# A change to a kernel

A Trainium2 kernel in raw Bass for eight cores. Each change is traced through the code before it is run; then its result is given, and at the end why.

## The inputs

From the reference program:

~~~python
kernel_name = 'mk_flamingo_gated_d1_seqx_r2_7ab65c'
~~~

The reference program's inputs, by name, type and shape, before any split over the cores:

~~~text
x: float32 [4, 1024, 512]
ctx_1024: float32 [4, 2048, 512]
mask_BxS2_ik0: int32 [4, 2048]
g_xattn: float32 [1]
g_ffn: float32 [1]
L0_xattn_Wq: float32 [512, 512]
L0_xattn_bq: float32 [512]
L0_xattn_Wk: float32 [512, 512]
L0_xattn_bk: float32 [512]
L0_xattn_Wv: float32 [512, 512]
L0_xattn_bv: float32 [512]
L0_ffn_m1: float32 [512, 64]
L0_ffn_m2: float32 [64, 32, 64]
L0_ffn_mb: float32 [32, 64]
L0_ffn_w1: float32 [512, 32, 64]
L0_ffn_w2: float32 [64, 32, 512]
L0_ffn_b2: float32 [512]
~~~

## The kernel

This version passes the check below. Parts that the changes do not touch are left out, as marked.

~~~python
from collections import namedtuple
from contextlib import ExitStack
from math import prod
import concourse.bass as bass
from concourse import mybir
F32 = mybir.dt.float32
F16 = mybir.dt.float16
I32 = mybir.dt.int32
ACT = mybir.ActivationFunctionType
ALU = mybir.AluOpType
AX_X = mybir.AxisListType.X
P = 128
B, SQ, SKV, D, H = 4, 1024, 2048, 512, 16
CORES = 8
W = D // H
SCALE = float(W) ** -0.5
MASKED = 10000.0
EPS = 1e-5
D1, D2 = 32, 64
DFF = D1 * D2
DL = 64
KT = D // P
FT = DFF // P
N = 512
BANKS = 8
HG = P // W
GROUPS = H // HG
CC = SKV // N
JT = SKV // P
ST = N // P
HALF = KT // 2
LN_STEPS = 10
HI0, HI1, LO, MASK_ROW, ONE_ROW, ROWS = 0, W, 2 * W, 3 * W, 3 * W + 1, 3 * W + 2
# ... lines 34 to 57 left out
AT_STAGE = {1: 0, 0: 8192, 2: 16384}
AT_W = {"k": 24576, "v": 32768, "q": 40960}
AT_SPILL, AT_PAIR_H, AT_PAIR_L = 49152, 57344, 65536
AT_OUT_H, AT_MASK, AT_ONES = 73728, 86016, 90112
AT_PROBS = {(0, 0): AT_STAGE[1], (0, 1): AT_W["k"], (1, 0): AT_W["v"], (1, 1): AT_PAIR_H}
AT_SUMS = (AT_PAIR_L, AT_OUT_H)
def norm_statistics(dve, n, moments, stats, small, step):
    base = LN_STEPS * n
    var_eps, root, inv, tmp, rstd = (small[:, k, :] for k in range(5))
    total, gap, mean = (moments[:, k, :] for k in range(3))
    dve.wait_ge(step, base + 1)
    dve.tensor_tensor(total, stats[:, :, 1], stats[:, :, 4], ALU.add)
    dve.tensor_tensor(gap, stats[:, :, 1], stats[:, :, 4], ALU.subtract)
    dve.tensor_tensor(tmp, stats[:, :, 2], stats[:, :, 5], ALU.add).then_inc(step, 1)
    dve.wait_ge(step, base + 2)
    dve.tensor_scalar(mean, total, 0.5, None, ALU.mult)
    dve.tensor_tensor(inv, gap, gap, ALU.mult)
    dve.tensor_scalar(rstd, tmp, 1.0 / D, EPS, ALU.mult, ALU.add).then_inc(step, 1)
    dve.wait_ge(step, base + 3)
    dve.scalar_tensor_tensor(var_eps, inv, 0.25, rstd, ALU.mult, ALU.add).then_inc(step, 1)
def norm_scale(dve, n, small, sqrt_done, step, unit=1.0):
    base = LN_STEPS * n
    var_eps, root, inv, tmp, rstd = (small[:, k, :] for k in range(5))
    dve.wait_ge(sqrt_done, n + 1)
    dve.reciprocal(inv, root).then_inc(step, 1)
    dve.wait_ge(step, base + 5)
    dve.tensor_tensor(tmp, inv, inv, ALU.mult).then_inc(step, 1)
    dve.wait_ge(step, base + 6)
    dve.tensor_tensor(rstd, tmp, var_eps, ALU.mult).then_inc(step, 1)
    dve.wait_ge(step, base + 7)
    dve.tensor_scalar(tmp, rstd, -0.5 * unit, 1.5 * unit, ALU.mult, ALU.add).then_inc(step, 1)
    dve.wait_ge(step, base + 8)
    dve.tensor_tensor(rstd, inv, tmp, ALU.mult).then_inc(step, 1)
# ... lines 91 to 93 left out
def pair_product(pe, out, left, right, tiles=range(KT), start=True, stop=True):
    for k in tiles:
        (lh, ll), (rh, rl) = left(k), right(k)
        pe.matmul(out, lh, rh, start=start and k == tiles[0], stop=False)
        pe.matmul(out, lh, rl, start=False, stop=False)
        last = pe.matmul(out, ll, rh, start=False, stop=stop and k == tiles[-1])
    return last
def project(nc, ctx, arena, ident, banks, x, ctxT, mask, WqT, WkT, WvT, bq, bk, stacks, V, maxima, neg_max, shift, shift_loaded, w1, w2,
            w_spilled, spill_stored, g_attn, g_ffn, gate):
    K, Q = stacks
# ... lines 104 to 110 left out
    STEPS = [("K", 0, m) for m in range(GROUPS)] + [("T", 0, k) for k in range(KT)]
# ... lines 112 to 119 left out
    SPILLS = 2 * KT * DFF // SPILL_COLS
# ... lines 121 to 130 left out
    def sb(name, shape, dt):
        return ctx.enter_context(nc.sbuf_tensor(name, shape, dt))
    def sem(name):
        return ctx.enter_context(nc.semaphore("p_" + name))
    stage = [carve(arena, AT_STAGE[i], (KT, N), F32) for i in range(STAGES)]
    w_pair = {n: carve(arena, AT_W[n], (2, KT, D), F16) for n in "kvq"}
    w_h, w_l = ({n: w_pair[n][:, i] for n in "kvq"} for i in range(2))
    pair_h = carve(arena, AT_PAIR_H, (2, KT, N), F16)
    pair_l = carve(arena, AT_PAIR_L, (2, KT, N), F16)
# ... lines 140 to 142 left out
    spill_pair = carve(arena, AT_SPILL, (2, KT, D), F16)
    bq_f = sb("bq_f", [P, KT], F32)
    bq_s = sb("bq_s", [P, KT], F32)
    bk_f = sb("bk_f", [P, KT], F32)
    ones_h = carve(arena, AT_ONES, (N,), F16)[0:H * CC]
    mask_b = carve(arena, AT_MASK, (SKV,), F16)
    stats = sb("stats", [P, ST, 6], F32)
    moments = sb("moments", [P, 3, ST], F32)
    small = sb("small", [P, 5, ST], F32)
# ... lines 152 to 190 left out
    def spill_out(n):
        pair, half = (w_pair["q"], spill_pair)[n % OUT_RING // 2], n % 2
        return pair[:, :, half * HALF:(half + 1) * HALF, :]
    def part(tensor, half):
        return tensor[:, half * HALF:(half + 1) * HALF, :]
# ... lines 196 to 208 left out
    def sync(sp):
        srcs = {"k": WkT, "v": WvT, "q": WqT}
        def load(name, halves=range(2)):
            n = load_of[name]
            for half in halves:
                to = part(stage[n % STAGES], half)
                if name == "x":
                    src = x[half * HALF * P:(half + 1) * HALF * P, :].rearrange("(s p) d -> p s d", p=P)
                elif name[0] == "c":
                    c = int(name[1])
                    src = ctxT[half * HALF * P:(half + 1) * HALF * P, c * N:(c + 1) * N].rearrange(
                        "(k p) t -> p k t", p=P)
                else:
                    src = srcs[name][half * HALF * P:(half + 1) * HALF * P, :].rearrange("(k p) o -> p k o", p=P)
                sp.dma_start(to, src).then_inc(loaded[n % STAGES][half], 16)
        def store(out, kind, c):
# ... lines 225 to 227 left out
            def rows(at, src, stored):
                for h in range(HG):
                    to = out[at:at + W, h, c] if kind == "K" else out[at:at + W, :, h, :]
                    sp.dma_start(to, src[h * W:(h + 1) * W]).then_inc(stored[f"{kind}{c}"], 16)
# ... lines 232 to 245 left out
        for n, g in enumerate((g_attn, g_ffn)):
            sp.dma_start(gate[:, 0, n:n + 1], g.partition_broadcast(P)).then_inc(gates_loaded, 16)
        sp.wait_ge(bank_filled, number("T", 0, KT - 1) + 1)
# ... lines 249 to 257 left out
        sp.dma_start(Q[MASK_ROW:MASK_ROW + 1].rearrange("o g h t -> o (g h t)"), ones_h[0:H, :]).then_inc(rows_stored, 16)
# ... lines 259 to 265 left out
    def gpsimd(pool):
        pool.memset(ident[:], 0.0).then_inc(ident_zero, 1)
        pool.wait_ge(ident_zero, 1)
        pool.affine_select(out=ident[:], in_=ident[:], compare_op=ALU.not_equal, fill=1.0, base=0,
# ... lines 270 to 272 left out
        def split_lo_of(name):
            for half in range(2):
                pool.wait_ge(split_hi, hi_number(name, half) + 1)
                pool.tensor_tensor(part(split_to(name, pair_l, w_l), half), part(source(name), half),
                                   part(split_to(name, pair_h, w_h), half), ALU.subtract
# ... lines 278 to 286 left out
        def spill_split(n):
            pool.wait_ge(spill_hi, n + 1)
            to = spill_out(n)
            pool.tensor_tensor(to[:, 1], spill_place(n), to[:, 0], ALU.subtract).then_inc(spill_lo, 1)
# ... lines 291 to 306 left out
    def scalar(act):
        def split(name, halves=range(2)):
# ... lines 309 to 314 left out
            for half in halves:
                wait_loaded(act, name, half)
                act.activation(part(split_to(name, pair_h, w_h), half), part(source(name), half), ACT.Copy
                               ).then_inc(split_hi, 1)
        def leave(n):
# ... lines 320 to 326 left out
            if kind == "V":
# ... lines 328 to 332 left out
                act.activation(V[:, c * ST + at, :], bank, ACT.Copy).then_inc(values_out, 1)
# ... lines 334 to 340 left out
            else:
                ins = act.activation(pair_h[:, PAIR["x"], at, :], bank, ACT.Copy)
            ins.then_inc(hi_done, 1)
        def spill_hi_of(n):
# ... lines 345 to 347 left out
            act.activation(spill_out(n)[:, 0], spill_place(n), ACT.Copy).then_inc(spill_hi, 1)
# ... lines 349 to 352 left out
        for n, (kind, c, at) in enumerate(STEPS):
# ... lines 354 to 358 left out
            if (kind, at) == ("T", KT - 1):
# ... lines 360 to 366 left out
            if (kind, c, at) == ("K", 2, 0):
                act.wait_ge(gates_loaded, 16 * 2)
                act.activation(gate[:, 1, :], gate[:, 0, :], ACT.Tanh)
            if n in SPILL_STEPS:
                spill_hi_of(SPILL_STEPS.index(n))
    def vector(dve):
        def weight_lo(name, halves=range(2)):
            for half in halves:
                dve.wait_ge(split_hi, hi_number(name, half) + 1)
                dve.tensor_tensor(part(split_to(name, pair_l, w_l), half), part(source(name), half),
                                  part(split_to(name, pair_h, w_h), half), ALU.subtract).then_inc(split_lo[name], 1)
        def leave(n):
# ... lines 379 to 382 left out
            if kind in "KQ" and at == 0:
                before = lo_buffer(kind, c)[1]
                if before is not None:
                    dve.wait_ge(before, LOWS)
            dve.wait_ge(hi_done, LOS[n] + 1)
            if kind == "T":
                ins = dve.tensor_tensor(pair_l[:, PAIR["x"], at, :], bank, pair_h[:, PAIR["x"], at, :], ALU.subtract)
            else:
                bias = bk_f if kind == "K" else bq_s
                ins = dve.scalar_tensor_tensor(out_l[:, lo_buffer(kind, c)[0], at, :], bank, bias[:, at:at + 1],
                                               out_h[:, hi_buffer(kind, c), at, :], ALU.add, ALU.subtract)
            ins.then_inc(lo_done, 1)
        def maximum(i, h):
# ... lines 396 to 399 left out
            dve.tensor_tensor_reduce(out=bank, in0=bank, in1=mask_b[:, c * N:(c + 1) * N], scale=1.0, scalar=LOWEST,
                                     op0=ALU.add, op1=ALU.max, accum_out=maxima[:, g, column:column + 1]
# ... lines 402 to 410 left out
        def norm_rows():
            rows = source("x")
            for s in range(ST):
                wait_loaded(dve, "x", s // HALF)
# ... lines 415 to 419 left out
            for s in range(ST):
                last = dve.tensor_scalar(rows[:, s, :], rows[:, s, :], moments[:, 2, s:s + 1], small[:, 4, s:s + 1],
                                         ALU.subtract, ALU.mult)
# ... lines 423 to 428 left out
        dve.tensor_scalar(bq_s[:], bq_f[:], SCALE, None, ALU.mult).then_inc(bias_ready, 1)
        for n, (kind, c, at) in enumerate(STEPS):
            if n > 0:
                leave(n - 1)
            if (kind, at) == ("Q", 1):
                dve.wait_ge(spread_loaded, 16)
                dve.tensor_scalar(mask_b[:], mask_spread, MASKED, -MASKED, ALU.mult, ALU.add).then_inc(spread_ready, 1)
# ... lines 436 to 445 left out
    def tensor(pe):
        def weight(name, cols):
            return lambda k: (w_h[name][:, k, cols], w_l[name][:, k, cols])
        def moving(name, cols=slice(0, N)):
            return lambda k: (pair_h[:, PAIR[name], k, cols], pair_l[:, PAIR[name], k, cols])
# ... lines 451 to 455 left out
        def step(n):
            kind, c, at = STEPS[n]
            bank = bank_of(n)
            cols = slice(at * P, (at + 1) * P)
            if kind == "T":
# ... lines 461 to 463 left out
                for s in range(ST):
                    last = pe.transpose(bank[:, s * P:(s + 1) * P], source("x")[:, s, cols], ident[:])
# ... lines 466 to 470 left out
            left, right = {"K": (weight("k", cols), moving(f"c{c}")),
                           "V": (moving(f"c{c}", cols), weight("v", slice(0, D)))}[kind]
            for k in range(KT):
                if kind == "K" and at == 0 and k % HALF == 0:
                    pe.wait_ge(split_lo[f"c{c}"], k // HALF + 1)
                last = pair_product(pe, bank, left, right, [k], start=(k == 0), stop=(k == KT - 1))
                if k == KT - 1:
# ... lines 478 to 482 left out
        def queries():
            def products(w, lo, last):
                for m in range(GROUPS):
                    n = number("Q", 0, m)
                    cols = slice(m * P, (m + 1) * P)
                    if w is w_h and not lo:
                        pe.wait_ge(lo_done, LOS[number("K", 0, m)] + 1)
                    for k in range(KT):
# ... lines 491 to 493 left out
                        ins = pe.matmul(bank_of(n), w["q"][:, k, cols], x[:, PAIR["x"], k, :],
                                        start=(w is w_h and not lo and k == 0), stop=(last and k == KT - 1))
# ... lines 496 to 502 left out
        def first_keys():
            groups = [slice(m * P, (m + 1) * P) for m in range(GROUPS)]
            def products(w, pair, half, start=False):
                for m, cols in enumerate(groups):
                    for k in range(half * HALF, (half + 1) * HALF):
                        pe.matmul(banks[:, m, :], w["k"][:, k, cols], pair[:, PAIR["c0"], k, :],
# ... lines 509 to 517 left out
            for m, cols in enumerate(groups):
                pair_product(pe, banks[:, m, :], weight("k", cols), moving("c0"), range(HALF, KT), start=False
                             ).then_inc(bank_filled, 1)
        def maxima_set(i):
# ... lines 522 to 527 left out
            for h in range(HG):
# ... lines 529 to 532 left out
                rows = slice(h * W, (h + 1) * W)
# ... lines 534 to 537 left out
        def turn():
            pe.wait_ge(neg_max_ready, 1)
            pe.wait_ge(set_free, HG * (TURN_STEP - FIRST_SET - 1) + 1)
            pe.transpose(banks[:, RING, 0:P], neg_max[:], ident[:]).then_inc(turn_filled, 1)
# ... lines 542 to 551 left out
def attend(nc, ctx, arena, before, ident, banks, x, bv, stacks, V, maxima, neg_max, shift, shift_loaded, w_spilled, spill_stored,
           x_f, heads, den, gate, w1_h, w1_l, w2_h, w2_l, m1, m2, mb, m1_f, m1_h, m1_l, m2_f, m2_1, m2_2, m1_ready, m2_ready, bias_ready):
    K, Q = stacks
    PAIRS = JT // 2
    UNITS = GROUPS * PAIRS
    QUADS = UNITS // 2
    QUADS_OF = PAIRS // 2
    SCORES = 2 * HG
    SCORE_RING, SLOT_RING, SUM_BANK, O_BANK, DEN_BANK = 3, 2, 5, 6, 7
    SLOT_BANK = SCORE_RING
    LAST_RING = SCORE_RING + 1
    LAST_SCORE = SCORES * PAIRS * (GROUPS - 1)
    assert LAST_SCORE % SCORE_RING == 0
    SPREAD = PAIRS * (GROUPS - 1) - 1
    EVEN = len(LATER) - 1
    items_of = [list(range(EVEN * u // SPREAD, EVEN * (u + 1) // SPREAD)) if u < SPREAD else [] for u in range(UNITS)]
    items_of[SPREAD] = [EVEN]
    SHARE_AT, VALUES_AT = (2, 5), 2
# ... lines 570 to 575 stand in the diff
    def sums_before(quad):
        return 3 * quad - (quad == QUADS)
    def pool_heads(g):
        return HG - 1 if g < GROUPS - 1 else HG // 2
    def sum_banks(g):
        return banks[:, SUM_BANK + 1 - (HG - pool_heads(g)):SUM_BANK + 1, :]
    def sb(name, shape, dt):
        return ctx.enter_context(nc.sbuf_tensor(name, shape, dt))
    def sem(name):
        return ctx.enter_context(nc.semaphore("a_" + name))
    probs = {at: carve(arena, AT_PROBS[at], (HG, N), F32) for at in AT_PROBS}
    quad_sum = [carve(arena, at, (HG, N), F32) for at in AT_SUMS]
    selector = carve(arena, AT_ONES, (GROUPS, W), F32)
    bv_f = carve(arena, AT_MASK + 2048, (D,), F32)
    mb_f = sb("mb_f", [P, DFF // P], F32)
    mb_h = sb("mb_h", [P, 2, DFF // P], F16)
    warm = sb("warm", [P, 1], F32)
    m1_loaded = sem("m1_loaded")
# ... lines 594 to 597 left out
    m1_hi = sem("m1_hi")
    m2_zeros = sem("m2_zeros")
    m2_hi = sem("m2_hi")
    zeros_ready = sem("selector_zeros")
# ... lines 602 to 610 left out
    pv_done = sem("pv_done")
    pool_summed = sem("pool_summed")
    dve_summed = sem("dve_summed")
    sum_copied = sem("sum_copied")
# ... lines 615 to 620 left out
    def sync(sp):
# ... lines 622 to 624 left out
        def load_weight(to, part, w, groups_done):
            if groups_done > 0:
                sp.wait_ge(exp_done, SCORES * PAIRS * groups_done)
            pieces, _, _, cols = w_spilled.shape
            to = to.rearrange("p k (m f) c -> p (k m) f c", f=cols // N)
            for f in range(cols // N):
# ... lines 631 to 633 left out
        sp.wait_ge(before["rows_stored"], before["rows"])
        sp.wait_ge(before["set_free"], HG * len(SETS))
        for name in ("Q0", "K3"):
            sp.wait_ge(before["high_stored"][name], before["highs"])
# ... lines 638 to 640 left out
        sp.dma_start(x_f[:], x.rearrange("(s p) d -> p s d", p=P)).then_inc(x_loaded, 16)
        for at in (0, DL):
            sp.dma_start(m1_f[:, :, at:at + DL], m1.rearrange("(k p) l -> p k l", p=P)).then_inc(m1_loaded, 16)
        load_weight(w1_l, 1, 0, 0)
        load_shift(1)
        load_weight(w1_h, 0, 0, 1)
# ... lines 647 to 659 left out
    def gpsimd(pool):
        pool.wait_ge(before["bank_filled"], before["steps"])
        pool.wait_ge(before["set_free"], HG * len(SETS))
        for name in ("K2", "K3"):
            pool.wait_ge(before["high_stored"][name], before["highs"])
        for quad in range(QUADS):
            total, own = quad_sum[quad % 2], pool_heads(quad // QUADS_OF)
            if quad >= 2:
                pool.wait_ge(den_done, quad - 1)
            pool.wait_ge(exp_done, SCORES * (2 * quad + 1))
            pool.tensor_tensor(total[:, 0:own], probs[0, 0][:, 0:own], probs[0, 1][:, 0:own], ALU.add
                               ).then_inc(pool_summed, 1)
            pool.wait_ge(exp_done, SCORES * (2 * quad + 1) + HG)
            pool.wait_ge(pool_summed, 3 * quad + 1)
            pool.tensor_tensor(total[:, 0:own], total[:, 0:own], probs[1, 0][:, 0:own], ALU.add
                               ).then_inc(pool_summed, 1)
            if quad < QUADS - 1:
                pool.wait_ge(exp_done, SCORES * (2 * quad + 2))
                pool.wait_ge(pool_summed, 3 * quad + 2)
                pool.tensor_tensor(total[:, 0:own], total[:, 0:own], probs[1, 1][:, 0:own], ALU.add
                                   ).then_inc(pool_summed, 1)
            if quad == RESIDUAL_AT[0] - 1:
                pool.wait_ge(bv_loaded, 16)
                pool.tensor_scalar(bv_f[:], bv_f[:], gate[:, 1, 0:1], None, ALU.mult).then_inc(bv_scaled, 1)
            if quad in RESIDUAL_AT:
                pool.wait_ge(x_loaded, 16)
# ... lines 686 to 691 stand in the diff
        pool.wait_ge(m2_hi, 1)
# ... lines 693 to 701 stand in the diff
            act.activation(heads[:, g, :], banks[:, O_BANK, :], ACT.Copy).then_inc(o_copied, 1)
        act.wait_ge(before["c3_split"], 2)
        for u in range(UNITS):
            quad = u // 2
            for q in range(SCORES):
                jj, h = divmod(q, HG)
                if h == 0 and u >= 2:
                    act.wait_ge(pv_done, 2 * (u - 2) + jj + 1)
                    act.wait_ge(pool_summed, 3 * (quad - 1) + (2 + jj if u % 2 else 1))
                    act.wait_ge(dve_summed, 2 * (u - 2) + jj + 1)
                act.wait_ge(scores_ready, SCORES * u + q + 1)
                act.activation(probs[u % 2, jj][:, h, :], banks[:, score_bank(SCORES * u + q), :], ACT.Exp
                               ).then_inc(exp_done, 1)
            if u == PAIRS:
                for stored in spill_stored:
                    act.wait_ge(stored, 16 * w_spilled.shape[0] // len(spill_stored))
            if u % PAIRS == 0 and u > 0:
                copy_o(u // PAIRS - 1)
# ... lines 720 to 729 stand in the diff
        act.activation(den[:], banks[:, DEN_BANK, :], ACT.Copy).then_inc(den_copied, 1)
    def vector(dve):
        def slot(n):
            kind, g = LATER[n][:2]
            bank = banks[:, SLOT_BANK + n % SLOT_RING, :]
            dve.wait_ge(slot_filled, n + 1)
            if kind == "turn":
                dve.tensor_copy(shift[:, g, :], bank[0:HG * ST, 0:P]).then_inc(slot_free, 1)
                return
            _, _, c, h, s = LATER[n]
            column = item_column(h, s, c)
            dve.tensor_reduce(maxima[:, g, column:column + 1], bank, AX_X, ALU.max).then_inc(slot_free, 1)
            if LATER[n] == chunk_items(g, CC - 1)[-1]:
                dve.wait_ge(slot_free, n + 1)
                dve.tensor_reduce(neg_max[:, 0:HG * ST], maxima[:, g, :].rearrange("p (r c) -> p r c", c=CC),
                                  AX_X, ALU.max, negate=True).then_inc(neg_max_ready, 1)
        def add(u, jj):
# ... lines 747 to 749 left out
            if p == 0 and jj == 0:
                if g > 0:
                    dve.wait_ge(sum_copied, g)
# ... lines 753 to 755 left out
            dve.tensor_tensor(total, total, terms, ALU.add).then_inc(dve_summed, 1)
        def copy_sum(g):
# ... lines 758 to 760 left out
            dve.tensor_copy(quad_sum[g % 2][:, pool_heads(g):HG, :], sum_banks(g)).then_inc(sum_copied, 1)
        dve.wait_ge(before["rows_stored"], before["rows"])
        dve.memset(selector[:], 0.0).then_inc(zeros_ready, 1)
        dve.wait_ge(zeros_ready, 1)
        for g in range(GROUPS):
            dve.memset(selector[:, g, g:g + 1], 1.0).then_inc(selector_ready, 1)
        for u in range(UNITS):
            todo = items_of[u]
            shares = [min(at, len(todo) // 2 if jj == 0 else len(todo)) for jj, at in enumerate(SHARE_AT)]
            for at in range(len(todo) + 1):
                for jj in range(2):
                    if u > 0 and shares[jj] == at:
                        add(u - 1, jj)
# ... lines 774 to 777 left out
            if u == ZERO_AT:
# ... lines 779 to 781 left out
                dve.tensor_tensor(mb_h[:, 1, :], mb_f[:], mb_h[:, 0, :], ALU.subtract).then_inc(mb_lo, 1)
# ... lines 783 to 785 left out
        add(UNITS - 1, 0)
        copy_sum(GROUPS - 1)
    def tensor(pe):
        def stacked(name):
            pe.wait_ge(before["high_stored"][name], before["highs"])
            pe.wait_ge(before["low_stored"][name], before["lows"])
        def slot(n):
# ... lines 793 to 796 left out
            elif n == 0:
                pe.wait_ge(before["values_out"], JT)
                pe.wait_ge(before["set_free"], HG * (len(SETS) - 1) + 1)
                stacked("K3")
            if kind == "turn":
                pe.wait_ge(neg_max_ready, g)
                pe.transpose(bank[:, 0:P], neg_max[:], ident[:]).then_inc(slot_filled, 1)
# ... lines 804 to 807 left out
        def scores(u, q):
# ... lines 809 to 811 left out
            if n == 0:
                pe.wait_ge(before["rows_stored"], before["rows"])
# ... lines 814 to 818 left out
            if n < SCORE_RING:
                pe.wait_ge(before["values_out"], JT - ST + n + 1)
# ... lines 821 to 828 left out
        def values(u, jj):
            g, p = divmod(u, PAIRS)
            pe.wait_ge(exp_done, SCORES * u + HG * (jj + 1))
            if u == 0 and jj == 0:
                pe.wait_ge(before["values_out"], JT)
                pe.wait_ge(before["set_free"], HG * len(SETS))
            if p == 0 and jj == 0 and g > 0:
                pe.wait_ge(o_copied, g)
            for h in range(HG):
                last = pe.matmul(banks[h * W:(h + 1) * W, O_BANK, :], V[:, 2 * p + jj, g * P + h * W:g * P + (h + 1) * W],
                                 probs[u % 2, jj][:, h, :], start=(p == 0 and jj == 0), stop=(p == PAIRS - 1 and jj == 1))
            last.then_inc(pv_done, 1)
        def sum_keys(g, terms, heads_of, start, stop):
            for h in heads_of:
                last = pe.matmul(banks[h * W:(h + 1) * W, DEN_BANK, :], selector[:, g, :], terms[:, h, :],
                                 start=start, stop=stop)
            return last
        def denominators(quad):
            g = quad // QUADS_OF
            if quad == 0:
                pe.wait_ge(selector_ready, GROUPS)
            pe.wait_ge(pool_summed, sums_before(quad + 1))
            last = sum_keys(g, quad_sum[quad % 2], range(pool_heads(g)), quad == 0, False)
            if quad % QUADS_OF == QUADS_OF - 1:
                pe.wait_ge(sum_copied, g + 1)
                last = sum_keys(g, quad_sum[g % 2], range(pool_heads(g), HG), g == 0, False)
            last.then_inc(den_done, 1)
        for u in range(UNITS):
            todo = items_of[u]
            for q in range(SCORES):
# ... lines 859 to 864 left out
                if q % HG == VALUES_AT and u > 0:
                    values(u - 1, q // HG)
            if u % 2 and u > 1:
                denominators(u // 2 - 1)
        values(UNITS - 1, 0)
        denominators(QUADS - 1)
        values(UNITS - 1, 1)
        sum_keys(GROUPS - 1, probs[1, 1], range(HG), False, True).then_inc(den_done, 1)
    return Stage(sync, gpsimd, scalar, vector, tensor, {
        "den_done": den_done, "sums": QUADS + 1, "den_copied": den_copied, "o_copied": o_copied, "w_loaded": w_loaded,
        "pv_done": pv_done, "values": 2 * UNITS, "pool_summed": pool_summed, "pool_sums": 3 * QUADS - 1, "sum_copied": sum_copied})
def ffn(nc, ctx, arena, before, ident, banks, stacks, V, x_f, heads, den, gate, m1_h, m1_l, m2_1, m2_2, m1_ready, m2_ready, bias_ready, b2,
        w1_h, w1_l, w2_h, w2_l, out):
    QT = DFF // N
    ITEMS = ST * QT
    GB = N // D2
    RT = N // P
# ... lines 882 to 895 stand in the diff
    lr_h = carve(arena, AT_PROBS[0, 0], (N,), F16)
    lr_l = carve(arena, AT_PROBS[0, 0] + 1024, (N,), F16)
    peak = sb("peak", [P, 2, GB], F32)
    goes_on = carve(arena, AT_PROBS[0, 0] + 2048, (N,), F32)
    is_peak = carve(arena, AT_PROBS[0, 1], (2, N), F32)
    count = carve(arena, AT_PROBS[0, 1] + 4096, (2, N), F32)
    act_pair = carve(arena, AT_PROBS[1, 0], (2, 2, N), F16)
    act_f = carve(arena, AT_PROBS[1, 0] + 4096, (2, N), F32)
    aT = carve(arena, AT_PROBS[1, 1], (TURNS, 2 * RT, P), F16)
    result = carve(arena, AT_SUMS[0] + 4096, (2, D), F32)
    b2_f = carve(arena, AT_SUMS[0], (D,), F32)
    b2_g = carve(arena, AT_SUMS[0] + 2048, (D,), F32)
    stats = sb("f_stats", [P, ST, 6], F32)
    moments = sb("f_moments", [P, 3, ST], F32)
    small = sb("f_small", [P, 5, ST], F32)
    b2_loaded = sem("b2_loaded")
    zeros_ready = sem("zeros_ready")
    b2_ready = sem("b2_ready")
    heads_turned = sem("heads_turned")
    heads_left = sem("heads_left")
    prep_filled = sem("prep_filled")
    prep_hi = sem("prep_hi")
# ... lines 918 to 924 stand in the diff
    biased = sem("biased")
    logits_filled = sem("logits_filled")
    mid_filled = sem("mid_filled")
    w2_done = sem("w2_done")
    peak_done = sem("peak_done")
    is_peak_done = sem("is_peak_done")
    count_done = sem("count_done")
    act_done = sem("act_done")
    high_done = sem("high_done")
    low_done = sem("low_done")
    turned = [sem(f"turned{i}") for i in range(TURNS)]
    last_turned = sem("last_turned")
    last_high = sem("last_high")
    last_low = sem("last_low")
    result_ready = sem("result_ready")
    result_stored = [sem(f"result_stored{i}") for i in range(2)]
    def prep_number(s, kind):
        return PREPS * s + kind
    def sync(sp):
        sp.wait_ge(before["den_done"], before["sums"] - 2)
        sp.dma_start(b2_f[:], b2.partition_broadcast(P)).then_inc(b2_loaded, 16)
        def store(s):
            sp.wait_ge(result_ready, s + 1)
            sp.dma_start(out[s * P:(s + 1) * P, :], result[:, s % 2, :]).then_inc(result_stored[s % 2], 16)
        for u in range(LAST):
            sp.wait_ge(low_done, u + 1)
            if u >= TURNS:
                sp.wait_ge(w2_done, u - TURNS + 1)
            sp.dma_start_transpose(aT[:, u % TURNS], act_pair[:, u % 2].rearrange("p i n -> p (i n)")).then_inc(turned[u % TURNS], 16)
            if u % QT == QT - 2 and u >= QT:
                store(u // QT - 1)
        store(ST - 1)
# ... lines 957 to 970 stand in the diff
        def root(s):
            norm_root(act, s, small[:, :, s:s + 1], sqrt_done, ln_step)
        def xT_hi(s):
            act.wait_ge(prep_filled, prep_number(s, AT_XT) + 1)
            act.activation(xT_h[:, :, s * P:(s + 1) * P], banks[:, PREP_BANK, :].rearrange("p (k t) -> p k t", t=P), ACT.Copy
                           ).then_inc(prep_hi, 1)
        def lr_hi(s):
            act.wait_ge(prep_filled, prep_number(s, AT_LR) + 1)
            act.activation(lr_h[:, s * P:(s + 1) * P], banks[:, PREP_BANK, 0:P], ACT.Copy).then_inc(prep_hi, 1)
        def high(u):
            act.wait_ge(act_done, u + 1)
            if u >= 2:
                act.wait_ge(turned[(u - 2) % TURNS], 16 * ((u - 2) // TURNS + 1))
            act.activation(act_pair[:, u % 2, 0], act_f[:, u % 2, :], ACT.Relu).then_inc(high_done, 1)
        def high_last():
            act.wait_ge(last_turned, 1)
            act.wait_ge(w2_done, LAST - TURNS + 1)
            act.activation(aT[:, LAST % TURNS, 0:RT].rearrange("p f t -> p (f t)"), banks[:, TURN_BANK, :], ACT.Relu
                           ).then_inc(last_high, 1)
# ... lines 990 to 1002 stand in the diff
                if q == 3:
# ... lines 1004 to 1025 stand in the diff
            dve.wait_ge(ln_step, LN_STEPS * s + 9)
            dve.tensor_scalar(xn[:, s, :], x1[:, s, :], moments[:, 2, s:s + 1], small[:, 4, s:s + 1],
                              ALU.subtract, ALU.mult).then_inc(ln_step, 1)
        def xT_lo(s):
            dve.wait_ge(prep_hi, prep_number(s, AT_XT) + 1)
            dve.tensor_tensor(xT_l[:, :, s * P:(s + 1) * P], banks[:, PREP_BANK, :].rearrange("p (k t) -> p k t", t=P),
                              xT_h[:, :, s * P:(s + 1) * P], ALU.subtract).then_inc(prep_free, 1)
        def lr_lo(s):
            dve.wait_ge(prep_hi, prep_number(s, AT_LR) + 1)
            rows = slice(DL, 2 * DL)
            dve.tensor_tensor(lr_l[rows, s * P:(s + 1) * P], banks[rows, PREP_BANK, 0:P], lr_h[rows, s * P:(s + 1) * P],
                              ALU.subtract).then_inc(prep_free, 1)
        def low(u):
            if u < 0:
                return
            dve.wait_ge(high_done, u + 1)
            dve.scalar_tensor_tensor(act_pair[:, u % 2, 1], act_f[:, u % 2, :], 0.0, act_pair[:, u % 2, 0],
                                     ALU.max, ALU.subtract).then_inc(low_done, 1)
        def low_last():
            dve.wait_ge(last_high, 1)
            dve.scalar_tensor_tensor(aT[:, LAST % TURNS, RT:].rearrange("p f t -> p (f t)"), banks[:, TURN_BANK, :], 0.0,
                                     aT[:, LAST % TURNS, 0:RT].rearrange("p f t -> p (f t)"), ALU.max, ALU.subtract
                                     ).then_inc(last_low, 1)
        def finish(u):
            if u < 0 or u % QT != QT - 1:
                return
            s = u // QT
            dve.wait_ge(w2_done, u + 1)
            dve.wait_ge(biased, s + 1)
            if s >= 2:
                dve.wait_ge(result_stored[s % 2], 16 * (s // 2))
            dve.scalar_tensor_tensor(result[:, s % 2, :], banks[:, Y_BANK, :], gate[:, 1, 1:2], x1[:, s, :],
                                     ALU.mult, ALU.add).then_inc(result_ready, 1)
        def item(u):
            par = u % 2
            logits = banks[:, par, :].rearrange("p (g d) -> p g d", d=D2)
            dve.wait_ge(logits_filled, u + 1)
            dve.tensor_reduce(peak[:, par, :], logits, AX_X, ALU.max).then_inc(peak_done, 1)
            dve.wait_ge(peak_done, u + 1)
            dve.tensor_tensor(is_peak[:, par, :].rearrange("p (g d) -> p g d", d=D2), logits,
                              peak[:, par, :].unsqueeze(2).to_broadcast([P, GB, D2]), ALU.is_equal
                              ).then_inc(is_peak_done, 1)
# ... lines 1068 to 1098 stand in the diff
                if q == 3:
                    lr_lo(s + 1)
        low_last()
        for u in range(ITEMS - 3, ITEMS):
            finish(u)
# ... lines 1104 to 1110 stand in the diff
            if s > 1:
                pe.wait_ge(prep_free, prep_number(s, 0))
            for g in range(GROUPS):
                last = pe.transpose(banks[:, HEADS_BANK[s], g * P:(g + 1) * P], heads[:, g, s * P:(s + 1) * P], ident[:])
            last.then_inc(heads_turned, 1)
        def turn_rows(s):
            pe.wait_ge(heads_left, s + 1)
            if s > 0:
                pe.wait_ge(prep_free, prep_number(s, AT_XT))
            pe.wait_ge(ln_step, LN_STEPS * (s + 1))
            for k in range(KT):
                last = pe.transpose(bank[:, k * P:(k + 1) * P], xn[:, s, k * P:(k + 1) * P], ident[:])
            last.then_inc(prep_filled, 1)
        def controller(s):
            pe.wait_ge(prep_free, prep_number(s, AT_LR))
            rows = slice(s * P, (s + 1) * P)
            pair_product(pe, bank[:, 0:P], lambda k: (m1_h[:, k, :], m1_l[:, k, :]),
                         lambda k: (xT_h[:, k, rows], xT_l[:, k, rows])).then_inc(prep_filled, 1)
        def item(u):
# ... lines 1130 to 1156 stand in the diff
                last = pe.transpose(banks[:, TURN_BANK, a * P:(a + 1) * P], act_f[:, LAST % 2, a * P:(a + 1) * P], ident[:])
            last.then_inc(last_turned, 1)
        def second(u):
            if u < 0:
                return
            s, q = divmod(u, QT)
            if u == LAST:
                pe.wait_ge(last_low, 1)
            else:
                pe.wait_ge(turned[u % TURNS], 16 * (u // TURNS + 1))
            if q == 0 and s > 0:
                pe.wait_ge(result_ready, s)
            pair_product(pe, banks[:, Y_BANK, :], lambda a: (aT[:, u % TURNS, a, :], aT[:, u % TURNS, RT + a, :]),
                         lambda a: (w2_h[:, q, a, :], w2_l[:, q, a, :]), range(RT),
                         start=(q == 0), stop=(q == QT - 1)).then_inc(w2_done, 1)
        pe.wait_ge(before["den_copied"], 1)
        pe.wait_ge(before["o_copied"], GROUPS)
        turn_den(0)
        turn_heads(0)
# ... lines 1176 to 1181 stand in the diff
            s, q = divmod(u, QT)
            item(u)
            if q == 3 and s + 1 < ST:
                controller(s + 1)
            second(u - 2)
            if s + 1 < ST:
                if q == 0 and s > 0:
                    turn_heads(s + 1)
                if q == 2:
                    turn_rows(s + 1)
        turn_last()
        second(ITEMS - 2)
        second(ITEMS - 1)
    return Stage(sync, gpsimd, scalar, vector, tensor, {})
def build(nc, x, ctxT, mask, g_attn, g_ffn, WqT, bq, WkT, bk, WvT, bv, m1, m2, mb, w1, w2, b2, out):
    with ExitStack() as ctx:
        def sb(name, shape, dt):
            return ctx.enter_context(nc.sbuf_tensor(name, shape, dt))
        ident = sb("ident", [P, P], F32)
        banks = ctx.enter_context(nc.psum_tensor("banks", [P, BANKS, N], F32))
        shift_loaded = ctx.enter_context(nc.semaphore("shift_loaded"))
        K = sb("K_stack", [P, HG, CC, GROUPS, N], F16)
        Q = sb("Q_stack", [P, GROUPS, HG, N], F16)
        V = sb("V", [P, JT, D], F32)
        maxima = sb("maxima", [P, GROUPS, ITEMS], F32)
        neg_max = sb("neg_max", [P, P], F32)
        shift = sb("shift", [HG * ST, GROUPS, P], F16)
        w_spilled = nc.dram_tensor("w_spilled", (2 * KT * 2, P, 2, DFF // 2), F16).ap()
        spill_stored = [ctx.enter_context(nc.semaphore(f"spill_stored{i}")) for i in range(4)]
        gate = sb("gate", [P, 2, 2], F32)
        arena = sb("arena", [P, ARENA // 2], F16)
        projected = project(nc, ctx, arena, ident, banks, x, ctxT, mask, WqT, WkT, WvT, bq, bk, (K, Q), V, maxima, neg_max, shift,
                            shift_loaded, w1, w2, w_spilled, spill_stored, g_attn, g_ffn, gate)
        x_f = carve(arena, AT_SPILL, (ST, D), F32)
        heads = carve(arena, AT_W["q"], (GROUPS, N), F32)
        den = carve(arena, AT_OUT_H + 8192, (N,), F32)
        m1_f = carve(arena, AT_OUT_H + 10240, (KT, 2 * DL), F32)
        m1_h = carve(arena, AT_MASK, (KT, 2 * DL), F16)
        m1_l = carve(arena, AT_MASK + 1024, (KT, 2 * DL), F16)
# ... lines 1221 to 1223 left out
        m1_ready, m2_ready, bias_ready = (ctx.enter_context(nc.semaphore(name)) for name in ("m1_ready", "m2_ready", "bias_ready"))
        w1_l = carve(arena, AT_STAGE[0], (KT, DFF // N, N), F16)
        w1_h, w2_h, w2_l = (K[:, :, :, g, :] for g in range(3))
        attended = attend(nc, ctx, arena, projected.sems, ident, banks, x, bv, (K, Q), V, maxima, neg_max, shift, shift_loaded,
                          w_spilled, spill_stored, x_f, heads, den, gate, w1_h, w1_l, w2_h, w2_l, m1, m2, mb, m1_f, m1_h, m1_l,
                          m2_f, m2_1, m2_2, m1_ready, m2_ready, bias_ready)
        fed = ffn(nc, ctx, arena, attended.sems, ident, banks, (K, Q), V, x_f, heads, den, gate, m1_h, m1_l, m2_1, m2_2,
                  m1_ready, m2_ready, bias_ready, b2, w1_h, w1_l, w2_h, w2_l, out)
# ... lines 1232 to 1257 left out
def kernel(x, ctx_1024, mask_BxS2_ik0, g_xattn, g_ffn, L0_xattn_Wq, L0_xattn_bq, L0_xattn_Wk, L0_xattn_bk,
# ... lines 1259 to 1264 left out
    shared = {
# ... lines 1266 to 1268 left out
        "bq": a(L0_xattn_bq).reshape(KT, P).T,
        "WkT": a(L0_xattn_Wk).T,
        "bk": a(L0_xattn_bk).reshape(KT, P).T,
# ... lines 1272 to 1283 left out
    masks = a(mask_BxS2_ik0)[:, None, :].repeat(H, axis=1).reshape(B, H * CC, N)
    per_core = []
    for core in range(CORES):
# ... lines 1287 to 1295 left out
~~~

## The check

Each version is built for the chip and then run in the instruction-level simulator with its race detector on. The run must end, and the outputs must be finite and agree with the reference within bounds. A version can fail by a data race, a semaphore race, a deadlock, NaN or inf, wrong values, a read of memory that it has not written, or a refusal by the build. The simulator fills memory that was never written with NaN and refuses most reads of bytes that still belong to an earlier tile. The race detector takes semaphore waits and drains, with what follows from them, as order. Queue order serves between TensorE's matmuls and transposes, except in the row-tile case below; on another engine it does not order a compute instruction's write after an earlier compute instruction's read, whatever the distance. It also counts as data races, when nothing orders them, two engines on one PSUM bank and 32-partition quadrant, reads included; two matmuls from different row tiles of one tiling mode into one bank and quadrant; and two Pool instructions in which different Q7 cores both read or both write the same 16 partitions, the cores being counted from each operand's start partition. A wait on an engine's compute instruction covers its earlier compute instructions. Most reads of SBUF or PSUM bytes last written under another tensor's name are refused, padding included.

## Change 1, to the kernel above

~~~diff
--- before.py
+++ after.py
@@ -570,6 +570,7 @@
     TURN_AT = HG
     ZERO_AT, HI_AT = UNITS - 7, UNITS - 4
     RESIDUAL_AT = (3, 5, 7, 9)
+    M1_AT = (12, 8)
     BIAS_HI, BIAS_LO = 0, W
     def score_bank(n):
         return n % SCORE_RING if n < LAST_SCORE else (n - LAST_SCORE) % LAST_RING
@@ -686,6 +687,9 @@
                 pool.wait_ge(bv_scaled, 1)
                 rows = x_f[:, RESIDUAL_AT.index(quad), :]
                 pool.tensor_tensor(rows, rows, bv_f[:], ALU.add)
+            if quad == M1_AT[1]:
+                pool.wait_ge(m1_hi, 1)
+                pool.tensor_tensor(m1_l[:], m1_f[:], m1_h[:], ALU.subtract).then_inc(m1_ready, 1)
         pool.wait_ge(exp_done, SCORES * UNITS)
         pool.wait_ge(pool_summed, 3 * QUADS - 1)
         pool.wait_ge(m2_loaded, 16 * 2)
@@ -693,9 +697,6 @@
         rows = slice(DL, 2 * DL)
         by_n = lambda t: t[rows, :].rearrange("p (q n) -> p q n", n=N)
         pool.tensor_tensor(m2_1[rows], by_n(m2_f), by_n(m2_2), ALU.subtract).then_inc(m2_ready, 1)
-        pool.wait_ge(m1_hi, 1)
-        pool.wait_ge(m2_ready, 2)
-        pool.tensor_tensor(m1_l[:], m1_f[:], m1_h[:], ALU.subtract).then_inc(m1_ready, 1)
     def scalar(act):
         def copy_o(g):
             act.wait_ge(pv_done, 2 * PAIRS * (g + 1))
@@ -720,10 +721,11 @@
             if u == 0:
                 act.wait_ge(mb_loaded, 16)
                 act.activation(mb_h[:, 0, :], mb_f[:], ACT.Copy).then_inc(mb_hi, 1)
+            if u == M1_AT[0]:
+                act.wait_ge(m1_loaded, 16 * 2)
+                act.activation(m1_h[:], m1_f[:], ACT.Copy).then_inc(m1_hi, 1)
         act.wait_ge(m2_loaded, 16 * 2)
         act.activation(m2_1[0:DL], m2_f[0:DL, :].rearrange("p (q n) -> p q n", n=N), ACT.Copy).then_inc(m2_ready, 1)
-        act.wait_ge(m1_loaded, 16 * 2)
-        act.activation(m1_h[:], m1_f[:], ACT.Copy).then_inc(m1_hi, 1)
         act.activation(warm[:], ident[:, 0:1], ACT.Sqrt)
         copy_o(GROUPS - 1)
         act.wait_ge(den_done, QUADS + 1)
@@ -882,14 +884,14 @@
     AT_XT, AT_LR, PREPS = 0, 1, 2
     PREP_BANK, Y_BANK, TURN_BANK = 7, 6, 4
     TURNS, LAST = 4, ITEMS - 1
-    DEN_BANK = [0, 1, 3, 5]
+    DEN_BANK, WARM_TURNS = [0] + [5] * (ST - 1), 44
     HEADS_BANK = [PREP_BANK, 4] + [PREP_BANK] * (ST - 2)
     def sb(name, shape, dt):
         return ctx.enter_context(nc.sbuf_tensor(name, shape, dt))
     def sem(name):
         return ctx.enter_context(nc.semaphore("f_" + name))
     x1 = V[:, 2 * QT:2 * QT + ST, :]
-    scale = sb("scale", [P, 2, ST, GROUPS, HG], F32)
+    scale = sb("scale", [P, ST * H], F32)
     xn = V[:, 2 * QT + ST:2 * QT + 2 * ST, :]
     K, Q = stacks
     xT_h, xT_l = (K[:, i, :, GROUPS - 1, :] for i in range(2, 4))
@@ -918,7 +920,6 @@
     prep_free = sem("prep_free")
     den_turned = sem("den_turned")
     inverted = sem("inverted")
-    scaled = sem("scaled")
     x1_done = sem("x1_done")
     ln_step = sem("f_ln_step")
     sqrt_done = sem("f_sqrt_done")
@@ -957,14 +958,9 @@
         for k in range(2):
             sp.wait_ge(result_stored[k], 16 * ST // 2)
     def gpsimd(pool):
-        pool.wait_ge(before["pv_done"], before["values"] - 3)
-        pool.wait_ge(before["sum_copied"], GROUPS)
-        pool.memset(lr_l[:], 1.0).then_inc(zeros_ready, 1)
-        pool.memset(goes_on[:], 2.0).then_inc(zeros_ready, 1)
-        pool.wait_ge(zeros_ready, 2)
-        pool.memset(goes_on[:].rearrange("p (g d) -> p g d", d=D2)[:, :, 0:1], 0.0).then_inc(zeros_ready, 1)
         pool.wait_ge(b2_ready, 1)
         for s in range(ST):
+            pool.wait_ge(w2_done, QT * s + 1)
             pool.wait_ge(ln_step, LN_STEPS * (s + 1))
             pool.tensor_tensor(x1[:, s, :], x1[:, s, :], b2_g[:], ALU.add).then_inc(biased, 1)
     def scalar(act):
@@ -990,13 +986,12 @@
         root(0)
         xT_hi(0)
         lr_hi(0)
-        root(1)
         for u in range(ITEMS):
             s, q = divmod(u, QT)
             if u > 0:
                 high(u - 1)
             if s + 1 < ST:
-                if q == 1 and s > 0:
+                if q == 1:
                     root(s + 1)
                 if q == 2:
                     xT_hi(s + 1)
@@ -1004,22 +999,28 @@
                     lr_hi(s + 1)
         high_last()
     def vector(dve):
-        def denominators(s):
-            dve.wait_ge(den_turned, s + 1)
-            dve.reciprocal(scale[:, 0, s], banks[:, DEN_BANK[s], 0:H].rearrange("p (g h) -> p g h", h=HG)
-                           ).then_inc(inverted, 1)
-            dve.wait_ge(inverted, s + 1)
-            dve.tensor_scalar(scale[:, 1, s], scale[:, 0, s], gate[:, 1, 0:1], None, ALU.mult).then_inc(scaled, 1)
+        def preset():
+            dve.wait_ge(before["pv_done"], before["values"] - 3)
+            dve.wait_ge(before["pool_summed"], before["pool_sums"])
+            dve.memset(lr_l[:], 1.0).then_inc(zeros_ready, 1)
+            dve.memset(goes_on[:], 2.0).then_inc(zeros_ready, 1)
+            dve.wait_ge(zeros_ready, 2)
+            dve.memset(goes_on[:].rearrange("p (g d) -> p g d", d=D2)[:, :, 0:1], 0.0).then_inc(zeros_ready, 1)
+        def denominators(tiles):
+            dve.wait_ge(den_turned, tiles[-1] + 1)
+            cols = slice(tiles[0] * H, (tiles[-1] + 1) * H)
+            dve.reciprocal(scale[:, cols], banks[:, DEN_BANK[tiles[0]], cols]).then_inc(inverted, len(tiles))
         def residual(s):
             bank = banks[:, HEADS_BANK[s], :]
             dve.wait_ge(heads_turned, s + 1)
-            dve.wait_ge(scaled, s + 1)
+            dve.wait_ge(inverted, s + 1)
             dve.tensor_tensor(xn[:, s, :].rearrange("p (h w) -> p h w", w=W), bank.rearrange("p (h w) -> p h w", w=W),
-                              scale[:, 1, s].rearrange("p g h -> p (g h)").unsqueeze(2).to_broadcast([P, H, W]), ALU.mult).then_inc(heads_left, 1)
+                              scale[:, s * H:(s + 1) * H].unsqueeze(2).to_broadcast([P, H, W]), ALU.mult).then_inc(heads_left, 1)
             dve.wait_ge(heads_left, s + 1)
-            dve.tensor_tensor(x1[:, s, :], xn[:, s, :], x_f[:, s, :], ALU.add).then_inc(x1_done, 1)
+            dve.scalar_tensor_tensor(x1[:, s, :], xn[:, s, :], gate[:, 1, 0:1], x_f[:, s, :], ALU.mult, ALU.add).then_inc(x1_done, 1)
             dve.wait_ge(x1_done, s + 1)
             dve.bn_stats(stats[:, s, :], x1[:, s, :]).then_inc(ln_step, 1)
+        def statistics(s):
             norm_statistics(dve, s, moments[:, :, s:s + 1], stats[:, s:s + 1, :], small[:, :, s:s + 1], ln_step)
         def norm(s):
             norm_scale(dve, s, small[:, :, s:s + 1], sqrt_done, ln_step)
@@ -1068,31 +1069,34 @@
             dve.wait_ge(is_peak_done, u + 1)
             dve.tensor_tensor_scan(count[:, par, :], goes_on[:], is_peak[:, par, :], 0.0, ALU.mult, ALU.add
                                    ).then_inc(count_done, 1)
-            dve.wait_ge(mid_filled, u + 1)
+            dve.wait_ge(mid_filled, u + 2)
             low(u - 1)
             dve.wait_ge(count_done, u + 1)
             dve.scalar_tensor_tensor(act_f[:, par, :], count[:, par, :], 1.0, banks[:, 2 + par, :],
                                      ALU.is_equal, ALU.mult).then_inc(act_done, 1)
-        denominators(0)
+        preset()
+        denominators(range(1))
         residual(0)
+        statistics(0)
         norm(0)
+        denominators(range(1, ST))
         xT_lo(0)
-        for s in range(1, ST):
-            denominators(s)
         residual(1)
         dve.wait_ge(zeros_ready, 3)
         lr_lo(0)
-        norm(1)
-        dve.wait_ge(b2_loaded, 16)
-        dve.tensor_scalar(b2_g[:], b2_f[:], gate[:, 1, 1:2], None, ALU.mult).then_inc(b2_ready, 1)
+        statistics(1)
         for u in range(ITEMS):
             s, q = divmod(u, QT)
             finish(u - 3)
             item(u)
+            if u == 0:
+                dve.wait_ge(b2_loaded, 16)
+                dve.tensor_scalar(b2_g[:], b2_f[:], gate[:, 1, 1:2], None, ALU.mult).then_inc(b2_ready, 1)
             if s + 1 < ST:
                 if q == 0 and s > 0:
                     residual(s + 1)
-                if q == 1 and s > 0:
+                    statistics(s + 1)
+                if q == 1:
                     norm(s + 1)
                 if q == 2:
                     xT_lo(s + 1)
@@ -1104,7 +1108,7 @@
     def tensor(pe):
         bank = banks[:, PREP_BANK, :]
         def turn_den(s):
-            pe.matmul(banks[:, DEN_BANK[s], 0:H], den[:, s * P:(s + 1) * P],
+            pe.matmul(banks[:, DEN_BANK[s], s * H:(s + 1) * H], den[:, s * P:(s + 1) * P],
                       ident[:].rearrange("p (h w) -> p w h", w=W)[:, 0:GROUPS, :], start=True, stop=True
                       ).then_inc(den_turned, 1)
         def turn_heads(s):
@@ -1130,27 +1134,25 @@
             s, q = divmod(u, QT)
             rows, cols = slice(s * P, (s + 1) * P), slice(q * N, (q + 1) * N)
             logits = banks[:, u % 2, :]
-            def first():
+            def first(tiles=range(KT)):
                 if u >= 2:
                     pe.wait_ge(act_done, u - 1)
                 pair_product(pe, banks[:, 2 + u % 2, :], lambda k: (xT_h[:, k, rows], xT_l[:, k, rows]),
-                             lambda k: (w1_h[:, k, q, :], w1_l[:, k, q, :])).then_inc(mid_filled, 1)
+                             lambda k: (w1_h[:, k, q, :], w1_l[:, k, q, :]), tiles, start=(tiles[0] == 0), stop=(tiles[-1] == KT - 1)
+                             ).then_inc(mid_filled, 1)
             if u == 0:
                 controller(0)
                 pe.wait_ge(before["w_loaded"], 16 * 8)
-                first()
+                first(range(HALF))
                 pe.wait_ge(m2_ready, 2)
                 pe.wait_ge(bias_ready, 16 * 2)
-            if u == 1:
-                pe.wait_ge(inverted, ST)
             if q == 0:
                 pe.wait_ge(prep_free, prep_number(s, AT_LR) + 1)
             if u >= 2:
                 pe.wait_ge(is_peak_done, u - 1)
             pe.matmul(logits, lr_h[:, rows], m2_1[:, q, :], start=True, stop=False)
             pe.matmul(logits, lr_l[:, rows], m2_2[:, cols], start=False, stop=True).then_inc(logits_filled, 1)
-            if u > 0:
-                first()
+            first(range(HALF, KT) if u == 0 else range(KT))
         def turn_last():
             pe.wait_ge(act_done, LAST + 1)
             for a in range(RT):
@@ -1176,6 +1178,8 @@
         for s in range(1, ST):
             turn_den(s)
         turn_heads(1)
+        for n in range(WARM_TURNS):
+            pe.transpose(banks[:, Y_BANK, 0:P], ident[:], ident[:])
         turn_rows(0)
         pe.wait_ge(m1_ready, 1)
         for u in range(ITEMS):
~~~

### Trace

1. Hunks in order.
- Attend constants: `M1_AT = (12, 8)`.
- Pool: the `m1_l` subtract moves into the quad loop at quad 8, and its `m2_ready` wait goes.
- ACT: the `m1_h` copy moves to u = 12.
- FFN constants: `DEN_BANK` becomes [0,5,5,5], `WARM_TURNS` is 44, `scale` becomes [P, 64], and `scaled` goes.
- FFN pool: the `lr_l`/`goes_on` memsets and their waits leave; a `w2_done` wait is added.
- ACT: `root(1)` moves to u = 1.
- DVE: `preset`, grouped `denominators`, the gate folded into the x1 update, `statistics` split off, `mid_filled` u+2, `b2_g` after item 0, `norm(1)` at u = 1.
- PE: den columns, `first` split at u = 0, the `inverted` wait removed, 44 transposes into bank 6.

2. m1 bytes. `m1_f` is 73728+10240 = 83968..86016; `m1_h` is 86016..87040; `m1_l` is 87040..88064. `quad_sum[1]` ends at 81920, `den` at 83968, and `bv_f` starts at 88064. None overlap. Is the old `mask_b` (86016..90112) still read by DVE when ACT writes at u = 12? ACT has waited `dve_summed` from u = 2 on, and that covers all earlier DVE work of the projection. Pool waited `set_free` HG*len(SETS). Closed.

3. Can the m1 waits stall? Both m1 DMAs are queued before the first `load_weight`, so `m1_loaded` reaches 32 without `exp_done` in the printed lines. ACT increments `m1_hi` after unit 12. Pool at quad 8 has already needed exps of unit 17, later on ACT's queue. Pool's read of `m1_f` follows the DMA through ACT's wait. No cycle.
The carve of `m2_f` is left out. In the old order ACT wrote `m1_h` without waiting for Pool's read of `m2_f`, so those two could not share bytes.

4. The removed `m2_ready` wait separated a Pool instruction on partitions 64..127 from a full one. With cores counted from the start partition, those use different cores on the same partitions. Is that order lost?
- Before it: the `m1_l` subtract and the sums start at partition 0, and `pool.wait_ge(pool_summed, 3 * QUADS - 1)`, 47, covers them, since quad 15's increments are later than quad 8.
- After it: the next Pool instruction is the x1 add at s = 0, behind `w2_done` 1. PE's `second(0)` follows `pe.wait_ge(m2_ready, 2)`, which needs both ACT's and Pool's increments. The order reaches Pool. Closed.

5. `preset` on DVE overwrites 1024..4096 of `probs[0,0]`. Last uses:
- PE `values(30,0)` gives `pv_done` 61 = 64-3, waited for.
- Pool reads in quad 15 are covered by `pool_summed` 47.
- ACT's write precedes them.
- DVE's own read in `add(30,0)` was formerly covered by Pool's `sum_copied` wait. DVE queue order would not serve. `add(30,1)` does `tensor_tensor(total, total, terms)` on the sum `add(30,0)` has just written. The wait lines of `add` are left out, but the passing version must order that read after the write, through `dve_summed` 61, since nothing else printed carries it. That same wait orders the read of `probs[0,0]` before the memsets.

The third memset waits for `zeros_ready` 2. `lr_lo(0)` follows the wait for 3, so PE's `lr_l` read behind `prep_free` 2 and the scan's `goes_on` read are ordered.

6. Denominators. `turn_den(0)` writes bank 0 columns 0:16; s = 1..3 write bank 5 columns 16:32, 32:48, 48:64, each with start. The Trainium skill's PSUM page says `first_mm` clears bits over the bank but not data, so the earlier columns survive. DVE reads bank 5 only after `den_turned` 4, with no PE write to it afterwards. Earlier, DVE's `copy_sum(3)` read banks 4..5, and PE waited `sum_copied` 4. Bank 0 is next written by the logits of u = 0, after `controller(0)` waited `prep_free` 1, later on DVE than the reciprocal.
`inverted` goes 1, then 4. `residual(1)` waits 2, met by 4; later residuals wait 3 and 4. Only DVE increments it. Is an increment of 3 accepted? The skill's overview says compute semaphores step by 1, and the engine rules elsewhere give no refusal for more; a small build risk stays open.

7. Removed `inverted` wait at u = 1: it guarded banks 1 and 3 as denominator banks. Nothing in the FFN puts denominators there now. Their earlier ACT readers are covered by `den_copied`. Closed.

8. Residual arithmetic: `xn` = heads × 1/den, then x1 = `xn`·gate + `x_f`, equal to the old value. Both SBUF tensors start at partition 0, and the [P,1] scalar is fp32. `heads_left` orders the `xn` read and `x1_done` the statistics. `norm(s)` writes `xn` later, behind the `x1_done` wait. `scale` columns s·16.. are in (g h) order, matching `p (h w)`.

9. `ln_step` counts: tile 0 gives 1..4, then `norm` 5..10; tile 1 gives 11..14 before the loop, then 15..20 at u = 1; tile 2 gives 21..24 at u = 4 and 25..30 at u = 5. ACT at u = 1 runs `high(0)` (`act_done` 1, from item 0), then `root(1)`. DVE at u = 1 runs item 1, whose `low(0)` needs `high_done` 1, then `norm(1)` on `sqrt_done` 2. PE's `turn_rows(1)` at u = 2 needs 20 and `heads_left` 2, both produced. No cycle.

10. Prologue. PE: den 0, heads 0, den 1..3, heads 1 (bank 4), warm turns, `turn_rows(0)` on `ln_step` 10 and `heads_left` 1. DVE reaches `norm(0)` needing only `den_turned` 1 and `heads_turned` 1. Then `xT_lo(0)` frees `controller(0)`. `lr_lo(0)` comes after `residual(1)`, which needs `heads_turned` 2, already issued. This runs through.

11. Warm transposes: fp32 `ident` into fp32 bank 6, columns 0:128. ACT's last read of that bank is behind `pe.wait_ge(before["o_copied"], GROUPS)`. The next writer is PE's `second(0)` with start. DVE reads it only after `w2_done`. Closed.

12. Split `first`: at u = 0, tiles 0,1 start bank 2 and increment `mid_filled` to 1; the logits go to bank 0 between them; tiles 2,3 continue with no start and reach 2. Item u ends at u+2, item 15 at 17. DVE waits u+2 each time. In `pair_product` the second call's start is false and its stop true at k = 3. Correct.

13. Bias path. `b2_g` is written after item 0; b2's DMA waits `den_done` 15, independent of the loop. Pool at s waits `w2_done` 4s+1 and `ln_step` 10(s+1). s = 0: both come early. s = 1: `second(4)` waits `result_ready` 1, from `finish(3)` on DVE at u = 6, which needs `w2_done` 4 and `biased` 1; `biased` 1 needs `w2_done` 1 only. s = 3: 13, with `second(12)` waiting for `finish(11)`, which needs `biased` 3 (from 9). No loop. The x1 rows are last read by `norm` at `ln_step` 10(s+1).

14. Weighing. No fault was found. The riskiest new access is DVE's memset of `lr_l` and `goes_on` over `probs[0,0]`, closed by `pv_done` 61, `pool_summed` 47 and the accumulation order inside `add`. The next is Pool's half-partition subtract, closed through `m2_ready` 2 and `w2_done` 1. What remains open is the increment of 3 and some unseen lines. The version is expected to pass.

Verdict before the run: it passes the check (chance of passing: 84 in 100).

### Result

The version passed the check.

## Why change 1 passed

A near version failed with a data race:

~~~text
PsumBankConflict: PSUM bank conflict (core 0): DVE READ(banks) and the earlier PE WRITE(banks) both use PSUM bank 5, partitions 0-31, and nothing orders them: the earlier instruction is PE instruction #1281 and engine DVE is only synchronized with PE instructions through #1274.
Prior Instruction I-4562 :  PE Matmult out=[dt.float32@banks_set+2608:[[4096, 128], [1, 16]]] in=[dt.float32@ident_set:[[128, 128], [1, 4], [32, 4]], dt.float32@arena_set+20864:[[22784, 128], [1, 128]]] start_tensor_calc=True stop_tensor_calc=True tile_size=(128, 128) tile_position=(0, 0)  update:S[f_den_turned]++1
[cut]
~~~

From that version to this one:

~~~diff
--- before.py
+++ after.py
@@ -885,5 +885,5 @@
     PREP_BANK, Y_BANK, TURN_BANK = 7, 6, 4
     TURNS, LAST = 4, ITEMS - 1
-    DEN_BANK, WARM_TURNS = 5, 44
+    DEN_BANK, WARM_TURNS = [0] + [5] * (ST - 1), 44
     HEADS_BANK = [PREP_BANK, 4] + [PREP_BANK] * (ST - 2)
     def sb(name, shape, dt):
@@ -1010,5 +1010,5 @@
             dve.wait_ge(den_turned, tiles[-1] + 1)
             cols = slice(tiles[0] * H, (tiles[-1] + 1) * H)
-            dve.reciprocal(scale[:, cols], banks[:, DEN_BANK, cols]).then_inc(inverted, len(tiles))
+            dve.reciprocal(scale[:, cols], banks[:, DEN_BANK[tiles[0]], cols]).then_inc(inverted, len(tiles))
         def residual(s):
             bank = banks[:, HEADS_BANK[s], :]
@@ -1109,5 +1109,5 @@
         bank = banks[:, PREP_BANK, :]
         def turn_den(s):
-            pe.matmul(banks[:, DEN_BANK, s * H:(s + 1) * H], den[:, s * P:(s + 1) * P],
+            pe.matmul(banks[:, DEN_BANK[s], s * H:(s + 1) * H], den[:, s * P:(s + 1) * P],
                       ident[:].rearrange("p (h w) -> p w h", w=W)[:, 0:GROUPS, :], start=True, stop=True
                       ).then_inc(den_turned, 1)
~~~

`denominators(range(1))` is the tightest point. DVE must invert tile 0's denominators as soon as `den_turned` is 1, while PE runs on through `turn_heads(0)` and `turn_den(1)` to `turn_den(3)`. `DEN_BANK, WARM_TURNS = [0] + [5] * (ST - 1), 44` puts tile 0 in bank 0 and tiles 1 to 3 in bank 5. The first reciprocal therefore shares no bank with those matmuls. PE next writes bank 0 with the logits of u = 0, behind `controller(0)`'s wait for `prep_free` 1, which follows the reciprocal. Bank 5 is read only after `den_turned` 4.

The near version had `DEN_BANK` = 5 for all tiles. The message's PE offset is 2608 = 5·512 + 48, which is `turn_den(3)`. Counting back from #1281 gives two more den matmuls, four head transposes, then `turn_den(0)` at #1274, exactly how far DVE was synchronized. The DVE read is thus very likely the first reciprocal. Disjoint columns do not help. The PSUM page and the check both set the rule by bank and 32-partition quadrant, reads included.

On a chip. No chip run of this version is shown, and a pass in the simulator leaves that open.

The trace in hindsight. Step 6 decided it and is sound.

- Step 5, "orders the read of `probs[0,0]` before the memsets", guesses at left-out lines of `add` for a needless point. `pool_heads(3)` is 2, so DVE's share is likely heads 2 and 3, bytes 4096..8192. The memsets touch 1024..4096, Pool's heads, covered by `pool_summed` 47.
- Step 10, "needing only `den_turned` 1 and `heads_turned` 1", is false. `preset` also waits for `pv_done` 61 and `pool_summed` 47, and `norm(0)` for `sqrt_done` 1. All are met.
- Step 13, "last read by `norm`", is false. `finish` reads `x1` later, after `biased`.

The pass settles the `inverted` increment of 3. Step 3's `m2_f` remark infers an unseen carve.

To carry over. When a wait for several PE results is split so that DVE starts on the first, check that the later PE writes, where nothing orders them after DVE's read, go to another bank or quadrant than the one being read; disjoint columns of one bank and quadrant still conflict.
